# Pair interactions staged as one full Gram per batch tile and read back as strided chunks: Gram products, DRAM staging, chunk tables, dense rows and weight loads

A Trainium2 kernel in raw Bass, reviewed for correctness before it was run.

## The reference

~~~python
import numpy as np
import jax
import jax.numpy as jnp
def _softmax(x, axis=-1):
    return jax.nn.softmax(x, axis=axis)
def _gelu(x):
    return jax.nn.gelu(x, approximate=True)
def _silu(x):
    return jax.nn.silu(x)
def _sigmoid(x):
    return jax.nn.sigmoid(x)
def _layernorm(x, axis=-1, eps=1e-05):
    m = jnp.mean(x, axis=axis, keepdims=True)
    v = jnp.var(x, axis=axis, keepdims=True)
    return (x - m) / jnp.sqrt(v + eps)
def _scatter_add(tgt, idx, src, axis=0):
    return tgt.at[idx].add(src)
def _segment_sum(src, seg, n):
    return jax.ops.segment_sum(src, seg, n)
kernel_name = 'mk_dlrm_tower_d1_rec_r8_4334e6'
def setup_inputs(seed: int=0):
    np.random.seed(seed)
    _w = jnp.asarray
    def _rec_inputs():
        import jax
        import jax.numpy as jnp
        _tk = jax.random.key(seed)
        dense_ctx = jax.random.normal(jax.random.fold_in(_tk, 190), (512, 16), jnp.float32)
        ids = jnp.stack([jax.random.randint(jax.random.fold_in(_tk, 200 + f), (512,), 0, v, jnp.int32) for f, v in enumerate([125000, 12500, 12500, 1250, 12500, 1000, 12500, 1250, 1250, 12500, 1000, 12500, 1000, 1250, 12500, 1250, 1250, 1250, 1250, 12500, 1250, 1250, 1250, 1000, 1000, 1000, 1250])], axis=1)
        tbl_0 = 0.05 * jax.random.normal(jax.random.fold_in(_tk, 500 + 0), (125000, 128), jnp.float32)
        tbl_1 = 0.05 * jax.random.normal(jax.random.fold_in(_tk, 500 + 1), (12500, 128), jnp.float32)
        tbl_2 = 0.05 * jax.random.normal(jax.random.fold_in(_tk, 500 + 2), (12500, 128), jnp.float32)
        tbl_3 = 0.05 * jax.random.normal(jax.random.fold_in(_tk, 500 + 3), (1250, 128), jnp.float32)
        tbl_4 = 0.05 * jax.random.normal(jax.random.fold_in(_tk, 500 + 4), (12500, 128), jnp.float32)
        tbl_5 = 0.05 * jax.random.normal(jax.random.fold_in(_tk, 500 + 5), (1000, 128), jnp.float32)
        tbl_6 = 0.05 * jax.random.normal(jax.random.fold_in(_tk, 500 + 6), (12500, 128), jnp.float32)
        tbl_7 = 0.05 * jax.random.normal(jax.random.fold_in(_tk, 500 + 7), (1250, 128), jnp.float32)
        tbl_8 = 0.05 * jax.random.normal(jax.random.fold_in(_tk, 500 + 8), (1250, 128), jnp.float32)
        tbl_9 = 0.05 * jax.random.normal(jax.random.fold_in(_tk, 500 + 9), (12500, 128), jnp.float32)
        tbl_10 = 0.05 * jax.random.normal(jax.random.fold_in(_tk, 500 + 10), (1000, 128), jnp.float32)
        tbl_11 = 0.05 * jax.random.normal(jax.random.fold_in(_tk, 500 + 11), (12500, 128), jnp.float32)
        tbl_12 = 0.05 * jax.random.normal(jax.random.fold_in(_tk, 500 + 12), (1000, 128), jnp.float32)
        tbl_13 = 0.05 * jax.random.normal(jax.random.fold_in(_tk, 500 + 13), (1250, 128), jnp.float32)
        tbl_14 = 0.05 * jax.random.normal(jax.random.fold_in(_tk, 500 + 14), (12500, 128), jnp.float32)
        tbl_15 = 0.05 * jax.random.normal(jax.random.fold_in(_tk, 500 + 15), (1250, 128), jnp.float32)
        tbl_16 = 0.05 * jax.random.normal(jax.random.fold_in(_tk, 500 + 16), (1250, 128), jnp.float32)
        tbl_17 = 0.05 * jax.random.normal(jax.random.fold_in(_tk, 500 + 17), (1250, 128), jnp.float32)
        tbl_18 = 0.05 * jax.random.normal(jax.random.fold_in(_tk, 500 + 18), (1250, 128), jnp.float32)
        tbl_19 = 0.05 * jax.random.normal(jax.random.fold_in(_tk, 500 + 19), (12500, 128), jnp.float32)
        tbl_20 = 0.05 * jax.random.normal(jax.random.fold_in(_tk, 500 + 20), (1250, 128), jnp.float32)
        tbl_21 = 0.05 * jax.random.normal(jax.random.fold_in(_tk, 500 + 21), (1250, 128), jnp.float32)
        tbl_22 = 0.05 * jax.random.normal(jax.random.fold_in(_tk, 500 + 22), (1250, 128), jnp.float32)
        tbl_23 = 0.05 * jax.random.normal(jax.random.fold_in(_tk, 500 + 23), (1000, 128), jnp.float32)
        tbl_24 = 0.05 * jax.random.normal(jax.random.fold_in(_tk, 500 + 24), (1000, 128), jnp.float32)
        tbl_25 = 0.05 * jax.random.normal(jax.random.fold_in(_tk, 500 + 25), (1000, 128), jnp.float32)
        tbl_26 = 0.05 * jax.random.normal(jax.random.fold_in(_tk, 500 + 26), (1250, 128), jnp.float32)
        _rk = jax.random.fold_in(_tk, 7)
        W_top1 = 0.0521996 * jax.random.normal(jax.random.fold_in(_tk, 801), (367, 512), jnp.float32)
        W_top2 = 0.0441942 * jax.random.normal(jax.random.fold_in(_tk, 802), (512, 256), jnp.float32)
        W_top3 = 0.0625 * jax.random.normal(jax.random.fold_in(_tk, 803), (256, 1), jnp.float32)
        b_top1 = jnp.zeros((512,), jnp.float32)
        b_top2 = jnp.zeros((256,), jnp.float32)
        return (dense_ctx, ids, tbl_0, tbl_1, tbl_2, tbl_3, tbl_4, tbl_5, tbl_6, tbl_7, tbl_8, tbl_9, tbl_10, tbl_11, tbl_12, tbl_13, tbl_14, tbl_15, tbl_16, tbl_17, tbl_18, tbl_19, tbl_20, tbl_21, tbl_22, tbl_23, tbl_24, tbl_25, tbl_26, W_top1, b_top1, W_top2, b_top2, W_top3)
    dense_ctx, ids, tbl_0, tbl_1, tbl_2, tbl_3, tbl_4, tbl_5, tbl_6, tbl_7, tbl_8, tbl_9, tbl_10, tbl_11, tbl_12, tbl_13, tbl_14, tbl_15, tbl_16, tbl_17, tbl_18, tbl_19, tbl_20, tbl_21, tbl_22, tbl_23, tbl_24, tbl_25, tbl_26, W_top1, b_top1, W_top2, b_top2, W_top3 = _rec_inputs()
    def _L0_rec_setup():
        import jax, jax.numpy as jnp
        import numpy as np
        NUM_FEATURES = 27
        EMBED_DIM = 128
        BATCH = 4096
        key = jax.random.key(seed)
        inputs = jax.random.normal(key, (BATCH, NUM_FEATURES, EMBED_DIM), dtype=jnp.float32)
        return {'inputs': inputs}
    _L0_rec_all = _L0_rec_setup()
    _L0_rec_in = {k: v for k, v in _L0_rec_all.items() if k in ()}
    del _L0_rec_all
    return {'dense_ctx': dense_ctx, 'ids': ids, 'tbl_0': tbl_0, 'tbl_1': tbl_1, 'tbl_2': tbl_2, 'tbl_3': tbl_3, 'tbl_4': tbl_4, 'tbl_5': tbl_5, 'tbl_6': tbl_6, 'tbl_7': tbl_7, 'tbl_8': tbl_8, 'tbl_9': tbl_9, 'tbl_10': tbl_10, 'tbl_11': tbl_11, 'tbl_12': tbl_12, 'tbl_13': tbl_13, 'tbl_14': tbl_14, 'tbl_15': tbl_15, 'tbl_16': tbl_16, 'tbl_17': tbl_17, 'tbl_18': tbl_18, 'tbl_19': tbl_19, 'tbl_20': tbl_20, 'tbl_21': tbl_21, 'tbl_22': tbl_22, 'tbl_23': tbl_23, 'tbl_24': tbl_24, 'tbl_25': tbl_25, 'tbl_26': tbl_26, 'W_top1': W_top1, 'b_top1': b_top1, 'W_top2': W_top2, 'b_top2': b_top2, 'W_top3': W_top3}
def reference(dense_ctx, ids, tbl_0, tbl_1, tbl_2, tbl_3, tbl_4, tbl_5, tbl_6, tbl_7, tbl_8, tbl_9, tbl_10, tbl_11, tbl_12, tbl_13, tbl_14, tbl_15, tbl_16, tbl_17, tbl_18, tbl_19, tbl_20, tbl_21, tbl_22, tbl_23, tbl_24, tbl_25, tbl_26, W_top1, b_top1, W_top2, b_top2, W_top3):
    import jax
    import jax.numpy as jnp
    def _L0_rec_ref(inputs):
        import jax, jax.numpy as jnp
        import numpy as np
        NUM_FEATURES = 27
        EMBED_DIM = 128
        BATCH = 4096
        interactions = jnp.einsum('bnd,bmd->bnm', inputs, inputs)
        n = inputs.shape[1]
        i, j = jnp.triu_indices(n, k=1)
        return interactions[:, i, j]
    e = jnp.stack([tbl_0[ids[:, 0]], tbl_1[ids[:, 1]], tbl_2[ids[:, 2]], tbl_3[ids[:, 3]], tbl_4[ids[:, 4]], tbl_5[ids[:, 5]], tbl_6[ids[:, 6]], tbl_7[ids[:, 7]], tbl_8[ids[:, 8]], tbl_9[ids[:, 9]], tbl_10[ids[:, 10]], tbl_11[ids[:, 11]], tbl_12[ids[:, 12]], tbl_13[ids[:, 13]], tbl_14[ids[:, 14]], tbl_15[ids[:, 15]], tbl_16[ids[:, 16]], tbl_17[ids[:, 17]], tbl_18[ids[:, 18]], tbl_19[ids[:, 19]], tbl_20[ids[:, 20]], tbl_21[ids[:, 21]], tbl_22[ids[:, 22]], tbl_23[ids[:, 23]], tbl_24[ids[:, 24]], tbl_25[ids[:, 25]], tbl_26[ids[:, 26]]], axis=1)
    z = _L0_rec_ref(e)
    z = z.reshape(z.shape[0], -1)
    h = jnp.concatenate([z, dense_ctx], axis=1)
    h = jnp.maximum(h @ W_top1 + b_top1, 0.0)
    h = jnp.maximum(h @ W_top2 + b_top2, 0.0)
    y = h @ W_top3
    return y
_drawn_inputs = setup_inputs
def setup_inputs(seed=0):
    import zlib
    import numpy as np
    out = dict(_drawn_inputs(seed))
    spreads = {'b_top1': (0.0, 0.1), 'b_top2': (0.0, 0.1)}
    factors = {}
    for name, (base, spread) in spreads.items():
        noise = np.random.default_rng([zlib.crc32(name.encode()), seed]).standard_normal(out[name].shape)
        drawn = base * np.exp(spread * noise) if base else spread * noise
        out[name] = jnp.asarray(drawn.astype(out[name].dtype))
    for name, factor in factors.items():
        out[name] = (out[name] * factor).astype(out[name].dtype)
    return out
~~~

## The kernel before

This version passed the check below.

~~~python
import concourse.bass as bass
from concourse import mybir
from contextlib import ExitStack
def dlrm_tower(nc, dense_rows, ids, picked_ids, gathered_tables, picked_tables,
               w1_chunks, b1_cols, w2, b2_cols, w3_cols, out):
    fp32 = mybir.dt.float32
    fp32r = mybir.dt.float32r
    i32 = mybir.dt.int32
    ALU = mybir.AluOpType
    ACT = mybir.ActivationFunctionType
    P = 128
    FG = len(gathered_tables) - 1
    FP, B = picked_ids.shape
    F = FG + FP
    D = gathered_tables[0].shape[1]
    T = B // P
    S = 2
    G = P // S
    H = 4 // S
    R = P // H
    Q = S * H
    GH = G // H
    QUADS = [list(range(f, min(f + 4, FG))) for f in range(0, FG, 4)]
    NQ = len(QUADS)
    def quad(t, q):
        return QUADS[q] + [FG] if t == T - 1 and q == NQ - 1 else QUADS[q]
    def looked_up(k):
        return B - P if k == FP - 1 else B
    GB = 16 // S
    GU = 2 * GB
    U = GH // GU
    J = F - 1
    DN = dense_rows.shape[0]
    NB = F // WIDTH
    NC = len(CHUNKS)
    PAIR_ROWS = [sum(WIDTH * (end - first) for b, first, end in chunk) for chunk in CHUNKS]
    ROWS = PAIR_ROWS[:NC - 1] + [PAIR_ROWS[NC - 1] + DN]
    N1 = w2.shape[0] // P
    N2 = w2.shape[1] // P
    ORDER = [0, 2, 1, 3]
    V = P
    CH = [t.shape[0] // V for t in picked_tables]
    CM = max(CH)
    WARM_UP = 14
    BY_ACT = [2 if chunks == min(CH) else 3 for chunks in CH]
    HOT_SPLIT = 3
    TABLES = 3
    PAUSE = 320
    SHORT = CH.count(min(CH))
    HELD = range(21, 21 + 4 * (FP - SHORT), 4)
    RING = 10
    DUE = [2, 3, 4, 5, 6, 7, 9, 10, 11]
    DURING_PICKS = len(DUE)
    BY_CHUNK = (0, T - 1)
    L1_SIGNALS = [0, N1, N1 + 2, N1 + 4]
    SP_READS = [(0, 1, 2), (0, 1, 2, 3), (0, 1, 2, 3), (0, 2)]
    ACT_READS = [(3,), (), (), (1,)]
    ctx = ExitStack()
    with ctx:
        def sb(name, shape, dt=fp32):
            return ctx.enter_context(nc.sbuf_tensor(name, shape, dt))
        def pb(name, shape, dt=fp32):
            return ctx.enter_context(nc.psum_tensor(name, shape, dt))
        def sem(name):
            return ctx.enter_context(nc.semaphore(name))
        ids_sb = sb("ids_sb", [P, T, FG + 1], i32)
        pick_ids = sb("pick_ids", [V, TABLES, B], i32)
        row_int = sb("row_int", [V, 2, CM], i32)
        row_no = sb("row_no", [V, 2, CM])
        table = sb("table", [V, TABLES, CM, D])
        parts = sb("parts", [V, 2, 2, CM, D], fp32r)
        hot = sb("hot", [V, 2, CM, B], fp32r)
        ident = sb("ident", [P, P])
        rows = sb("rows", [P, RING, 4, D])
        ET = sb("ET", [P, T, G, F, S])
        gram = sb("gram", [P, 2, S, F, GH])
        zT = sb("zT", [P, T, NC, P])
        w1_sb = sb("w1_sb", [P, NC, N1 * P])
        w2_sb = sb("w2_sb", [P, N1, N2 * P])
        w3_sb = sb("w3_sb", [P, N2])
        b1_sb = sb("b1_sb", [P, N1])
        b2_sb = sb("b2_sb", [P, N2])
        h1 = sb("h1", [P, N1, P])
        h2 = sb("h2", [P, N2, P])
        y_sb = table[0:1, 0, 0:B // D, :].rearrange("o a d -> o (a d)")
        pause = sb("pause", [P, PAUSE])
        psT = pb("psT", [P, 2, 4, P])
        psG = pb("psG", [P, 2, 2, 512])
        psH = pb("psH", [P, 2, 4, P])
        def h1_psum(t, n):
            return psG[:, n // 2, n % 2, 0:P] if t in BY_CHUNK else psH[:, n // 2, n % 2, :]
        def h2_psum(t, n):
            if t == 0:
                return psG[:, 0, 0, P * (n + 1):P * (n + 2)]
            return psH[:, n, 2, :] if t == T - 1 else psH[:, 0, 2 + n, :]
        def y_psum(t):
            if t == 0:
                return psG[0:1, 1, 0, P:2 * P]
            return psH[0:1, 0 if t == T - 1 else 1, 3, :]
        psP = psG[:, :, 0, :]
        psN = psH[:, 1, 0, 0:2 * CM].rearrange("p (x c) -> p x c", x=2)
        blocks = nc.dram_tensor("pair_blocks", (T, NB, S, G, WIDTH * GH), fp32, kind="Internal").ap()
        ids_in = sem("ids_in")
        banks_zero = sem("banks_zero")
        ident_zero = sem("ident_zero")
        ident_ready = sem("ident_ready")
        w1_in = sem("w1_in")
        w2_in = sem("w2_in")
        small_in = sem("small_in")
        dense_in = sem("dense_in")
        paused = sem("paused")
        gathered = [[sem(f"gathered_{t}_{q}") for q in range(NQ)] for t in range(T)]
        first_ids_in = sem("first_ids_in")
        pick_ids_in = [sem(f"pick_ids_in_{k}") for k in range(FP)]
        row_int_ready = sem("row_int_ready")
        row_no_ready = sem("row_no_ready")
        table_in = [sem(f"table_in_{k}") for k in range(FP)]
        distance_ready = sem("distance_ready")
        last_hot_ready = sem("last_hot_ready")
        half_hot_ready = sem("half_hot_ready")
        hot_ready = sem("hot_ready")
        high_ready = sem("high_ready")
        first_half_ready = sem("first_half_ready")
        low_ready = sem("low_ready")
        filled = sem("filled")
        picked = sem("picked")
        picked_out = sem("picked_out")
        et_dve = sem("et_dve")
        et_act = sem("et_act")
        multiplied = [sem(f"multiplied_{h}") for h in range(H)]
        gram_dve = sem("gram_dve")
        gram_act = sem("gram_act")
        last_block_out = [sem(f"last_block_out_{t}") for t in range(T)]
        other_blocks_out = [sem(f"other_blocks_out_{t}") for t in range(T)]
        chunk_in = [[sem(f"chunk_in_{t}_{c}") for c in range(NC)] for t in range(T)]
        l1_done = sem("l1_done")
        l2_done = sem("l2_done")
        l3_done = sem("l3_done")
        h1_dve = sem("h1_dve")
        h1_act = sem("h1_act")
        h2_dve = sem("h2_dve")
        h2_act = sem("h2_act")
        y_ready = sem("y_ready")
        out_done = sem("out_done")
        def write_last_block(eng, t, s):
            eng.dma_start(blocks[t, NB - 1, s, :, :],
                          gram[s:P:S, t % 2, s, WIDTH * (NB - 1):F, :].rearrange("q j g -> q (j g)")
                          ).then_inc(last_block_out[t], 16)
        def write_other_blocks(eng, t, s):
            src = gram[s:P:S, t % 2, s, 0:WIDTH * (NB - 1), :]
            eng.dma_start(blocks[t, 0:NB - 1, s, :, :].rearrange("b q x -> q b x"),
                          src.rearrange("q (b j) g -> q b (j g)", b=NB - 1)).then_inc(other_blocks_out[t], 16)
        def wait_block_of(eng, t, c):
            if CHUNKS[c][0][0] == NB - 1:
                eng.wait_ge(last_block_out[t], 16 * S)
            else:
                eng.wait_ge(other_blocks_out[t], 16 * S)
        def wait_written(eng, t):
            eng.wait_ge(last_block_out[t], 16 * S)
            eng.wait_ge(other_blocks_out[t], 16 * S)
        def read_pairs(eng, t, c):
            r = 0
            for b, first, end in CHUNKS[c]:
                n = WIDTH * (end - first)
                src = blocks[t, b, :, :, :].rearrange("s (h i) x -> (s h) i x", h=H)[:, first:end, :]
                eng.dma_start(zT[r:r + n, t, c, :].rearrange("r (q g) -> r q g", q=Q),
                              src.rearrange("q i (j g) -> (i j) q g", g=GH)).then_inc(chunk_in[t][c], 16)
                r += n
        def row_number(k, c):
            return row_no[:, int(CH[k] != min(CH)), c:c + 1]
        BY_DVE = [n >= DURING_PICKS and n % 2 == 0 for n in range(T * NQ)]
        def wait_copied(eng, n):
            if sum(BY_DVE[:n]):
                eng.wait_ge(et_dve, sum(BY_DVE[:n]))
            if n - sum(BY_DVE[:n]):
                eng.wait_ge(et_act, n - sum(BY_DVE[:n]))
        def quad_views(n):
            fs = quad(*divmod(n, NQ))
            return (ET[:, n // NQ, :, fs[0]:fs[-1] + 1, :],
                    psT[:, n % 2, 0:len(fs), :].rearrange("d f (s g) -> d g f s", s=S))
        def unit_views(m, bank):
            t, u = divmod(m, U)
            g = GU * u + GB * bank
            return (gram[:, t % 2, :, :, g:g + GB].rearrange("p s j g -> p g j s"),
                    psG[:, m % 2, bank, 0:GB * S * F].rearrange("p (g j s) -> p g j s", j=F, s=S))
        def units(t):
            return [("unit", U * t + u) for u in range(U)]
        def quads(a, b):
            return [("quad", n) for n in range(a, b)]
        def mlp(t):
            return [("layer1", t), ("layer2", t), ("layer2_end", t)]
        steps = quads(9, 10) + units(0) + [("write", 0), ("unit", U)] + quads(10, 12) + [("unit", U + 1), ("read", 0), ("write", 1)]
        steps += units(2) + [("write", 2)] + quads(12, 13) + mlp(0) + quads(13, 14)
        steps += [("layer1", 1), ("layer3", 0), ("layer2", 1), ("layer2_end", 1)] + quads(14, 16) + [("layer3", 1)]
        steps += units(3) + [("write", 3)]
        steps += mlp(2) + [("read", T - 1), ("layer3", T - 2), ("chunk", 0), ("chunk", 1), ("chunk", 2),
                           ("chunk", 3), ("relu1", T - 1), ("layer2", T - 1), ("layer3", T - 1)]
        block = ctx.enter_context(nc.Block())
        @block.sync
        def _(sp):
            sp.dma_start(ids_sb[:, :, :], ids).then_inc(ids_in, 16)
            for k in range(FP):
                if k >= TABLES:
                    sp.wait_ge(hot_ready, 2 * (k - TABLES + 1))
                    sp.wait_ge(last_hot_ready, k - TABLES + 1)
                if k == 0:
                    sp.dma_start(pick_ids[:, 0, B // 2:B], picked_ids[0, B // 2:B].partition_broadcast(V)).then_inc(pick_ids_in[0], 16)
                else:
                    sp.dma_start(pick_ids[:, k % TABLES, :], picked_ids[k].partition_broadcast(V)
                                 ).then_inc(pick_ids_in[k], 16)
                if k >= TABLES:
                    sp.wait_ge(low_ready, k - TABLES + 1)
                sp.dma_start(table[:, k % TABLES, 0:CH[k], :],
                             picked_tables[k].rearrange("(p c) d -> p c d", c=CH[k])).then_inc(table_in[k], 16)
            sp.dma_start(w1_sb[:, :, :], w1_chunks).then_inc(w1_in, 16)
            sp.dma_start(zT[PAIR_ROWS[NC - 1]:ROWS[NC - 1], :, NC - 1, :],
                         dense_rows.rearrange("k (t p) -> k t p", p=P)).then_inc(dense_in, 16)
            sp.dma_start(w2_sb[:, :, :], w2.rearrange("(k p) n -> p k n", p=P)).then_inc(w2_in, 16)
            sp.dma_start(b1_sb[:, :], b1_cols).then_inc(small_in, 16)
            sp.dma_start(b2_sb[:, :], b2_cols).then_inc(small_in, 16)
            sp.dma_start(w3_sb[:, :], w3_cols).then_inc(small_in, 16)
            for t in range(T):
                sp.wait_ge(gram_dve, U * (t + 1))
                sp.wait_ge(gram_act, U * (t + 1))
                write_last_block(sp, t, 0)
                write_other_blocks(sp, t, 0)
                for c in SP_READS[t]:
                    wait_block_of(sp, t, c)
                    read_pairs(sp, t, c)
            sp.wait_ge(y_ready, T)
            sp.dma_start(out.rearrange("b o -> o b"), y_sb[:, :]).then_inc(out_done, 16)
            sp.wait_ge(out_done, 16)
        @block.gpsimd
        def _(pool):
            pool.memset(ident[:, :], 0.0).then_inc(ident_zero, 1)
            pool.wait_ge(ident_zero, 1)
            pool.affine_select(out=ident[:, :], in_=ident[:, :], compare_op=ALU.not_equal, fill=1.0, base=0,
                               pattern=[[-1, P]], channel_multiplier=1).then_inc(ident_ready, 1)
            for x, chunks in enumerate((min(CH), max(CH))):
                pool.iota(row_int[:, x, :], pattern=[[1, CM]], base=0, channel_multiplier=chunks
                          ).then_inc(row_int_ready, 1)
            pool.wait_ge(row_int_ready, 2)
            pool.wait_ge(ids_in, 16)
            def write_scratch(pauses):
                if pauses:
                    pool.wait_ge(paused, pauses)
                pool.memset(pause[:, :], 0.0).then_inc(paused, 1)
                return pauses + 1
            pauses = 0
            number = 0
            for n in range(T * NQ):
                t, q = divmod(n, NQ)
                if n >= RING:
                    pool.wait_ge(filled, n - RING + 1)
                for x, f in enumerate(quad(t, q)):
                    if number in HELD:
                        pool.wait_ge(hot_ready, 2 * (SHORT + HELD.index(number) + 1))
                        pauses = write_scratch(pauses)
                    pool.indirect_dma_start(
                        out=rows[:, n % RING, x, :], out_offset=None, in_=gathered_tables[f],
                        in_offset=bass.IndirectOffsetOnAxis(ap=ids_sb[:, t, f:f + 1], axis=0),
                    ).then_inc(gathered[t][q], 16)
                    number += 1
                    if x == len(quad(t, q)) - 1 and number < HELD[0]:
                        pauses = write_scratch(pauses)
            wait_block_of(pool, T - 1, 3)
            read_pairs(pool, T - 1, 3)
        @block.tensor
        def _(pe):
            def transposes(n):
                t, q = divmod(n, NQ)
                pe.wait_ge(gathered[t][q], 16 * len(quad(t, q)))
                if n >= 2:
                    wait_copied(pe, n - 1)
                for x, f in enumerate(quad(t, q)):
                    last = pe.transpose(psT[:, n % 2, x, :], rows[:, n % RING, x, :], ident[:, :])
                last.then_inc(filled, 1)
            def pick(k):
                if k >= 2:
                    pe.wait_ge(picked_out, k - 1)
                for x, ready in enumerate((high_ready, low_ready)):
                    if k == 0 and x == 0:
                        pe.wait_ge(first_half_ready, 1)
                    else:
                        pe.wait_ge(ready, k + 1)
                    for c in range(CH[k]):
                        if k == 0 and x == 0 and c == CH[k] // 2:
                            pe.wait_ge(high_ready, 1)
                        if k == 0 and x == 0 and c == 0:
                            pe.wait_ge(half_hot_ready, 1)
                        if x == 0:
                            own = CH[k] - BY_ACT[k]
                            if c < own:
                                pe.wait_ge(hot_ready, 2 * k + (1 if c < HOT_SPLIT else 2))
                            else:
                                pe.wait_ge(last_hot_ready, k + 1)
                        last = pe.matmul(psP[:, k % 2, 0:looked_up(k)], parts[:, k % 2, x, c, :], hot[:, k % 2, c, 0:looked_up(k)],
                                         start=x == 0 and c == 0, stop=x == 1 and c == CH[k] - 1)
                last.then_inc(picked, 1)
            def product_unit(m):
                t, u = divmod(m, U)
                if u == 0:
                    wait_copied(pe, NQ * (t + 1))
                if m == 0:
                    pe.wait_ge(picked_out, FP)
                    pe.wait_ge(banks_zero, 1)
                for bank in range(2):
                    if m >= 2:
                        pe.wait_ge(gram_act if bank else gram_dve, m - 1)
                    for x in range(GB):
                        for h in range(H):
                            group = ET[:, t, GH * h + GU * u + GB * bank + x, :, :].rearrange("d f s -> d (f s)")
                            last = pe.matmul(psG[R * h:R * h + S * J, m % 2, bank, S * F * x:S * F * (x + 1)],
                                             group[:, 0:S * J], group, start=True, stop=True)
                            if x == GB - 1:
                                last.then_inc(multiplied[h], 1)
            def layer1(t):
                for c in range(NC):
                    pe.wait_ge(chunk_in[t][c], 16 * len(CHUNKS[c]))
                if t > 1:
                    pe.wait_ge(y_ready, t)
                for n in range(N1):
                    for c in range(NC):
                        last = pe.matmul(h1_psum(t, n), w1_sb[0:ROWS[c], c, P * n:P * (n + 1)],
                                         zT[0:ROWS[c], t, c, :], start=c == 0, stop=c == NC - 1)
                    if n % 2 == 1:
                        last.then_inc(l1_done, 1)
            def layer1_chunk(t, c):
                products = U * (T if t == T - 1 else T - 1)
                if c == 0 and t == 0:
                    pe.wait_ge(w1_in, 16)
                    pe.wait_ge(dense_in, 16)
                pe.wait_ge(chunk_in[t][c], 16 * len(CHUNKS[c]))
                for n in ORDER if c == NC - 1 else range(N1):
                    if c == 0:
                        pe.wait_ge(gram_act if n % 2 else gram_dve, products - 1 + n // 2)
                    last = pe.matmul(h1_psum(t, n), w1_sb[0:ROWS[c], c, P * n:P * (n + 1)],
                                     zT[0:ROWS[c], t, c, :], start=c == 0, stop=c == NC - 1)
                    if c == NC - 1:
                        last.then_inc(l1_done, 1)
            def layer2(t, outputs):
                if t == 0:
                    pe.wait_ge(w2_in, 16)
                if t not in BY_CHUNK:
                    pe.wait_ge(h1_dve, 2 * (t + 1))
                    order = [(k, n) for n in outputs for k in range(N1)]
                else:
                    order = [(k, n) for n in outputs for k in ORDER]
                first, end = order[0][0], order[-1][0]
                for k, n in order:
                    pe.wait_ge(h1_dve if k < 2 else h1_act, 2 * t + 1 + k % 2)
                    last = pe.matmul(h2_psum(t, n), w2_sb[:, k, P * n:P * (n + 1)], h1[:, k, :],
                                     start=k == first, stop=k == end)
                    if k == end:
                        last.then_inc(l2_done, 1)
            def layer3(t):
                if t == 0:
                    pe.wait_ge(small_in, 48)
                elif t < T - 1:
                    pe.wait_ge(y_ready, t)
                for k in range(N2):
                    if k == 1 and t == T - 1:
                        pe.wait_ge(h2_act, 1)
                    else:
                        pe.wait_ge(h2_dve, N2 * t + k + 1)
                    last = pe.matmul(y_psum(t), w3_sb[:, k:k + 1], h2[:, k, :], start=k == 0, stop=k == N2 - 1)
                last.then_inc(l3_done, 1)
            pe.wait_ge(ident_ready, 1)
            for x in range(WARM_UP):
                pe.matmul(psH[:, 0, 0, :], ident[:, :], ident[:, :], start=True, stop=True)
            for x in range(FP):
                pick(x)
                for n in range(DURING_PICKS):
                    if DUE[n] == x:
                        transposes(n)
            for step, x in steps:
                if step == "unit":
                    product_unit(x)
                elif step == "quad":
                    transposes(x)
                elif step == "layer1" and x in BY_CHUNK:
                    for c in range(NC):
                        layer1_chunk(x, c)
                elif step == "layer1":
                    layer1(x)
                elif step == "layer2":
                    layer2(x, range(1 if x < T - 1 else N2))
                elif step == "layer2_end":
                    layer2(x, range(1, N2))
                elif step == "layer3":
                    layer3(x)
                elif step == "chunk":
                    layer1_chunk(T - 1, x)
        @block.vector
        def _(dve):
            def quad_copy(n):
                if BY_DVE[n]:
                    dve.wait_ge(filled, n + 1)
                    dve.tensor_copy(*quad_views(n)).then_inc(et_dve, 1)
            def first_hot():
                shape = [V, HOT_SPLIT, B // 2]
                numbers = psN[:, 0, 0:HOT_SPLIT].unsqueeze(2).to_broadcast(shape)
                dve.wait_ge(first_ids_in, 16)
                dve.tensor_tensor(hot[:, 0, 0:HOT_SPLIT, 0:B // 2], pick_ids[:, 0, 0:B // 2].unsqueeze(1).to_broadcast(shape),
                                  numbers, ALU.is_equal).then_inc(half_hot_ready, 1)
                dve.wait_ge(pick_ids_in[0], 16)
                dve.tensor_tensor(hot[:, 0, 0:HOT_SPLIT, B // 2:B], pick_ids[:, 0, B // 2:B].unsqueeze(1).to_broadcast(shape),
                                  numbers, ALU.is_equal).then_inc(hot_ready, 1)
            def make_hot(k):
                dve.wait_ge(pick_ids_in[k], 16)
                if k >= 2:
                    dve.wait_ge(picked, k - 1)
                own = CH[k] - BY_ACT[k]
                for first, end in ((0, HOT_SPLIT), (HOT_SPLIT, own))[k == 0:]:
                    many = looked_up(k)
                    shape = [V, end - first, many]
                    numbers = psN[:, int(CH[k] != min(CH)), first:end]
                    dve.tensor_tensor(hot[:, k % 2, first:end, 0:many], pick_ids[:, k % TABLES, 0:many].unsqueeze(1).to_broadcast(shape),
                                      numbers.unsqueeze(2).to_broadcast(shape), ALU.is_equal).then_inc(hot_ready, 1)
            def split_low(k):
                dve.wait_ge(high_ready, k + 1)
                dve.tensor_tensor(parts[:, k % 2, 1, 0:CH[k], :], table[:, k % TABLES, 0:CH[k], :],
                                  parts[:, k % 2, 0, 0:CH[k], :], ALU.subtract).then_inc(low_ready, 1)
            def unit_copies(m):
                if m // U >= 2:
                    wait_written(dve, m // U - 2)
                for h in range(H):
                    dve.wait_ge(multiplied[h], 2 * m + 1)
                dve.tensor_copy(*unit_views(m, 0)).then_inc(gram_dve, 1)
            def relu1(t):
                for n in range(2):
                    dve.wait_ge(l1_done, L1_SIGNALS[t] + 1 + (2 * n if t in BY_CHUNK else 0))
                    dve.tensor_scalar(h1[:, n, :], h1_psum(t, n), b1_sb[:, n:n + 1], 0.0, ALU.add, ALU.max
                                      ).then_inc(h1_dve, 1)
            def relu2(t):
                if t < T - 1:
                    dve.wait_ge(l2_done, N2 * (t + 1))
                else:
                    dve.wait_ge(l2_done, N2 * t + 1)
                for n in range(N2 if t < T - 1 else 1):
                    dve.tensor_scalar(h2[:, n, :], h2_psum(t, n), b2_sb[:, n:n + 1], 0.0, ALU.add, ALU.max
                                      ).then_inc(h2_dve, 1)
            def take_y(t):
                dve.wait_ge(l3_done, t + 1)
                dve.tensor_copy(y_sb[:, P * t:P * (t + 1)], y_psum(t)).then_inc(y_ready, 1)
            dve.memset(psG[:, :, 1, :], 0.0).then_inc(banks_zero, 1)
            dve.wait_ge(row_no_ready, 2)
            first_hot()
            for k in range(FP):
                make_hot(k)
                split_low(k)
            dve.wait_ge(small_in, 48)
            for step, x in steps:
                if step == "unit":
                    unit_copies(x)
                elif step == "quad":
                    quad_copy(x)
                elif step in ("layer1", "relu1"):
                    relu1(x)
                elif step == "layer2_end" or step == "layer2" and x == T - 1:
                    relu2(x)
                elif step == "layer3":
                    take_y(x)
        @block.scalar
        def _(act):
            def quad_copy(n):
                if not BY_DVE[n]:
                    act.wait_ge(filled, n + 1)
                    act.copy(*quad_views(n)).then_inc(et_act, 1)
            def pick_copy(k):
                act.wait_ge(picked, k + 1)
                tiles = looked_up(k) // P
                act.copy(ET[:, 0:tiles, :, F - 1 - k, :], psP[:, k % 2, 0:P * tiles].rearrange("d (t s g) -> d t g s", t=tiles, s=S)
                         ).then_inc(picked_out, 1)
            def split_high(k):
                act.wait_ge(table_in[k], 16)
                if k >= 2:
                    act.wait_ge(picked, k - 1)
                half = CH[k] // 2
                if k == 0:
                    act.copy(parts[:, k % 2, 0, 0:half, :], table[:, k % TABLES, 0:half, :]).then_inc(first_half_ready, 1)
                    act.copy(parts[:, k % 2, 0, half:CH[k], :], table[:, k % TABLES, half:CH[k], :]).then_inc(high_ready, 1)
                else:
                    act.copy(parts[:, k % 2, 0, 0:CH[k], :], table[:, k % TABLES, 0:CH[k], :]).then_inc(high_ready, 1)
            def make_last_hot(k):
                if k == 0:
                    act.wait_ge(first_ids_in, 16)
                act.wait_ge(pick_ids_in[k], 16)
                chunks = range(CH[k] - BY_ACT[k], CH[k])
                for c in chunks:
                    act.activation(hot[:, k % 2, c, 0:looked_up(k)], pick_ids[:, k % TABLES, 0:looked_up(k)], ACT.Abs, bias=row_number(k, c),
                                   scale=-1.0).then_inc(distance_ready, 1)
                act.wait_ge(distance_ready, sum(BY_ACT[:k + 1]))
                last = hot[:, k % 2, chunks[0]:CH[k], 0:looked_up(k)]
                act.activation(last, last, ACT.Relu, bias=1.0, scale=-1.0).then_inc(last_hot_ready, 1)
            def unit_copies(m):
                if m // U >= 2:
                    wait_written(act, m // U - 2)
                for h in range(H):
                    act.wait_ge(multiplied[h], 2 * m + 2)
                act.copy(*unit_views(m, 1)).then_inc(gram_act, 1)
            def write_half(t):
                act.wait_ge(gram_dve, U * (t + 1))
                act.wait_ge(gram_act, U * (t + 1))
                write_last_block(act, t, 1)
                write_other_blocks(act, t, 1)
            def read_half(t):
                for c in ACT_READS[t]:
                    wait_block_of(act, t, c)
                    read_pairs(act, t, c)
            def relu1(t):
                for n in range(2, 4):
                    act.wait_ge(l1_done, L1_SIGNALS[t] + 2 + (2 * (n - 2) if t in BY_CHUNK else 0))
                    act.activation(h1[:, n, :], h1_psum(t, n), ACT.Relu, bias=b1_sb[:, n:n + 1]).then_inc(h1_act, 1)
            def last_relu2():
                act.wait_ge(l2_done, N2 * T)
                act.activation(h2[:, 1, :], h2_psum(T - 1, 1), ACT.Relu, bias=b2_sb[:, 1:2]).then_inc(h2_act, 1)
            act.dma_start(pick_ids[:, 0, 0:B // 2], picked_ids[0, 0:B // 2].partition_broadcast(V)).then_inc(first_ids_in, 16)
            act.wait_ge(row_int_ready, 2)
            act.copy(row_no[:, :, :], row_int[:, :, :]).then_inc(row_no_ready, 1)
            act.copy(psN, row_int[:, :, :]).then_inc(row_no_ready, 1)
            act.wait_ge(row_no_ready, 2)
            split_high(0)
            make_last_hot(0)
            for x in range(FP):
                if x + 1 < FP:
                    split_high(x + 1)
                    make_last_hot(x + 1)
                pick_copy(x)
                for n in range(DURING_PICKS):
                    if DUE[n] == x:
                        quad_copy(n)
            act.wait_ge(small_in, 48)
            for step, x in steps:
                if step == "unit":
                    unit_copies(x)
                elif step == "quad":
                    quad_copy(x)
                elif step == "write":
                    write_half(x)
                elif step == "read":
                    read_half(x)
                elif step in ("layer1", "relu1"):
                    relu1(x)
                elif step == "layer2" and x == T - 1:
                    last_relu2()
def feature_order(sizes, picked):
    by_size = sorted(range(len(sizes)), key=lambda f: (-sizes[f], f))
    gather, pick = by_size[:-picked], by_size[-picked:]
    return gather, pick[::-1]
def chunk_rows(features, n_dense):
    n = len(features)
    def pair(i, j):
        a, b = sorted((features[i], features[j]))
        return a * n - a * (a + 1) // 2 + b - a - 1 if i < j else -1
    chunks = [[pair(i, j) for b, first, end in chunk for i in range(first, end)
               for j in range(WIDTH * b, WIDTH * (b + 1))] for chunk in CHUNKS]
    chunks[-1] += [n * (n - 1) // 2 + x for x in range(n_dense)]
    return [c + [-1] * (128 - len(c)) for c in chunks]
PICKED = 12
WIDTH = 9
CHUNKS = [[(2, 0, 14)], [(1, 0, 14)], [(0, 0, 8), (1, 14, 17)], [(2, 14, 26)]]
def kernel(**inputs):
    import numpy as np
    import concourse.bacc as bacc
    from concourse.bass_utils import run_bass_kernel_spmd
    def columns(v):
        return np.ascontiguousarray(np.asarray(v).reshape(-1, 128).T)
    ids = np.asarray(inputs["ids"])
    n_dense = inputs["dense_ctx"].shape[1]
    gather, pick = feature_order([inputs[f"tbl_{f}"].shape[0] for f in range(ids.shape[1])], PICKED)
    w1 = np.asarray(inputs["W_top1"])
    w1_chunks = np.zeros((128, len(CHUNKS), w1.shape[1]), w1.dtype)
    for c, chunk in enumerate(chunk_rows(gather + pick[::-1], n_dense)):
        for p, row in enumerate(chunk):
            if row >= 0:
                w1_chunks[p, c] = w1[row]
    gathered = gather + pick[-1:]
    arrays = {
        "in_dense": np.ascontiguousarray(np.asarray(inputs["dense_ctx"]).T),
        "in_ids": np.ascontiguousarray(ids[:, gathered].reshape(-1, 128, len(gathered)).transpose(1, 0, 2)),
        "in_picked_ids": np.ascontiguousarray(ids[:, pick].T),
        "in_w1": w1_chunks,
        "in_b1": columns(inputs["b_top1"]),
        "in_w2": np.ascontiguousarray(inputs["W_top2"]),
        "in_b2": columns(inputs["b_top2"]),
        "in_w3": columns(inputs["W_top3"]),
    }
    for f in gather + pick:
        table = np.asarray(inputs[f"tbl_{f}"])
        if f in pick:
            table = np.concatenate([table, np.zeros((-len(table) % 128, table.shape[1]), table.dtype)])
        arrays[f"in_tbl_{f}"] = np.ascontiguousarray(table)
    nc = bacc.Bacc("TRN2", target_bir_lowering=False, num_devices=1)
    aps = {name: nc.dram_tensor(name, a.shape, mybir.dt.from_np(a.dtype), kind="ExternalInput").ap()
           for name, a in arrays.items()}
    out = nc.dram_tensor("out_y", (ids.shape[0], 1), mybir.dt.float32, kind="ExternalOutput").ap()
    dlrm_tower(nc, aps["in_dense"], aps["in_ids"], aps["in_picked_ids"],
               [aps[f"in_tbl_{f}"] for f in gathered], [aps[f"in_tbl_{f}"] for f in pick],
               aps["in_w1"], aps["in_b1"], aps["in_w2"], aps["in_b2"], aps["in_w3"], out)
    r = run_bass_kernel_spmd(nc, [arrays], core_ids=[0])
    return r.results[0]["out_y"]
~~~

## The change

The products now cover all 27 features on both sides, so each batch tile's Gram goes to DRAM as one contiguous matrix per sample half. Because 27 is -1 modulo 7, reading the flattened Gram with steps of 7 and 28 picks every unordered feature pair exactly once. That packs 351 pairs and 16 dense rows into three contraction chunks instead of four, which shortens layer 1. The dense rows and biases load early, and the two large weight loads wait until DVE's one-hot work is done.

~~~diff
--- before.py
+++ after.py
@@ -28,14 +28,14 @@
         return B - P if k == FP - 1 else B
     GB = 16 // S
     GU = 2 * GB
     U = GH // GU
-    J = F - 1
     DN = dense_rows.shape[0]
-    NB = F // WIDTH
     NC = len(CHUNKS)
-    PAIR_ROWS = [sum(WIDTH * (end - first) for b, first, end in chunk) for chunk in CHUNKS]
-    ROWS = PAIR_ROWS[:NC - 1] + [PAIR_ROWS[NC - 1] + DN]
+    PAIR_ROWS = [sum(end - first for step, offset, first, end in chunk) for chunk in CHUNKS]
+    DENSE_IN = 2
+    DH = DN // DENSE_IN
+    ROWS = [n + (DH if c < DENSE_IN else 0) for c, n in enumerate(PAIR_ROWS)]
     N1 = w2.shape[0] // P
     N2 = w2.shape[1] // P
     ORDER = [0, 2, 1, 3]
     V = P
@@ -52,10 +52,11 @@
     DUE = [2, 3, 4, 5, 6, 7, 9, 10, 11]
     DURING_PICKS = len(DUE)
     BY_CHUNK = (0, T - 1)
     L1_SIGNALS = [0, N1, N1 + 2, N1 + 4]
-    SP_READS = [(0, 1, 2), (0, 1, 2, 3), (0, 1, 2, 3), (0, 2)]
-    ACT_READS = [(3,), (), (), (1,)]
+    SP_READS = [(0, 1), (0, 1, 2), (0, 1, 2), (0,)]
+    ACT_READS = [(2,), (), (), (1,)]
+    POOL_READS = (2,)
     ctx = ExitStack()
     with ctx:
         def sb(name, shape, dt=fp32):
             return ctx.enter_context(nc.sbuf_tensor(name, shape, dt))
@@ -98,9 +99,9 @@
                 return psG[0:1, 1, 0, P:2 * P]
             return psH[0:1, 0 if t == T - 1 else 1, 3, :]
         psP = psG[:, :, 0, :]
         psN = psH[:, 1, 0, 0:2 * CM].rearrange("p (x c) -> p x c", x=2)
-        blocks = nc.dram_tensor("pair_blocks", (T, NB, S, G, WIDTH * GH), fp32, kind="Internal").ap()
+        grams = nc.dram_tensor("pair_grams", (T, S, G, F * GH), fp32, kind="Internal").ap()
         ids_in = sem("ids_in")
         banks_zero = sem("banks_zero")
         ident_zero = sem("ident_zero")
         ident_ready = sem("ident_ready")
@@ -129,10 +130,9 @@
         et_act = sem("et_act")
         multiplied = [sem(f"multiplied_{h}") for h in range(H)]
         gram_dve = sem("gram_dve")
         gram_act = sem("gram_act")
-        last_block_out = [sem(f"last_block_out_{t}") for t in range(T)]
-        other_blocks_out = [sem(f"other_blocks_out_{t}") for t in range(T)]
+        gram_out = [sem(f"gram_out_{t}") for t in range(T)]
         chunk_in = [[sem(f"chunk_in_{t}_{c}") for c in range(NC)] for t in range(T)]
         l1_done = sem("l1_done")
         l2_done = sem("l2_done")
         l3_done = sem("l3_done")
@@ -141,31 +141,21 @@
         h2_dve = sem("h2_dve")
         h2_act = sem("h2_act")
         y_ready = sem("y_ready")
         out_done = sem("out_done")
-        def write_last_block(eng, t, s):
-            eng.dma_start(blocks[t, NB - 1, s, :, :],
-                          gram[s:P:S, t % 2, s, WIDTH * (NB - 1):F, :].rearrange("q j g -> q (j g)")
-                          ).then_inc(last_block_out[t], 16)
-        def write_other_blocks(eng, t, s):
-            src = gram[s:P:S, t % 2, s, 0:WIDTH * (NB - 1), :]
-            eng.dma_start(blocks[t, 0:NB - 1, s, :, :].rearrange("b q x -> q b x"),
-                          src.rearrange("q (b j) g -> q b (j g)", b=NB - 1)).then_inc(other_blocks_out[t], 16)
-        def wait_block_of(eng, t, c):
-            if CHUNKS[c][0][0] == NB - 1:
-                eng.wait_ge(last_block_out[t], 16 * S)
-            else:
-                eng.wait_ge(other_blocks_out[t], 16 * S)
+        def write_gram(eng, t, s):
+            eng.dma_start(grams[t, s, :, :], gram[s:P:S, t % 2, s, :, :].rearrange("q j g -> q (j g)")
+                          ).then_inc(gram_out[t], 16)
         def wait_written(eng, t):
-            eng.wait_ge(last_block_out[t], 16 * S)
-            eng.wait_ge(other_blocks_out[t], 16 * S)
+            eng.wait_ge(gram_out[t], 16 * S)
         def read_pairs(eng, t, c):
             r = 0
-            for b, first, end in CHUNKS[c]:
-                n = WIDTH * (end - first)
-                src = blocks[t, b, :, :, :].rearrange("s (h i) x -> (s h) i x", h=H)[:, first:end, :]
+            for step, offset, first, end in CHUNKS[c]:
+                n = end - first
+                src = grams[t, :, :, :].rearrange("s (h i) x -> (s h) (i x)", h=H)
+                src = src[:, 0:step * GH * end].rearrange("q (m k g) -> k m q g", k=step, g=GH)
                 eng.dma_start(zT[r:r + n, t, c, :].rearrange("r (q g) -> r q g", q=Q),
-                              src.rearrange("q i (j g) -> (i j) q g", g=GH)).then_inc(chunk_in[t][c], 16)
+                              src[offset, first:end, :, :]).then_inc(chunk_in[t][c], 16)
                 r += n
         def row_number(k, c):
             return row_no[:, int(CH[k] != min(CH)), c:c + 1]
         BY_DVE = [n >= DURING_PICKS and n % 2 == 0 for n in range(T * NQ)]
@@ -193,9 +183,9 @@
         steps += units(2) + [("write", 2)] + quads(12, 13) + mlp(0) + quads(13, 14)
         steps += [("layer1", 1), ("layer3", 0), ("layer2", 1), ("layer2_end", 1)] + quads(14, 16) + [("layer3", 1)]
         steps += units(3) + [("write", 3)]
         steps += mlp(2) + [("read", T - 1), ("layer3", T - 2), ("chunk", 0), ("chunk", 1), ("chunk", 2),
-                           ("chunk", 3), ("relu1", T - 1), ("layer2", T - 1), ("layer3", T - 1)]
+                           ("relu1", T - 1), ("layer2", T - 1), ("layer3", T - 1)]
         block = ctx.enter_context(nc.Block())
         @block.sync
         def _(sp):
             sp.dma_start(ids_sb[:, :, :], ids).then_inc(ids_in, 16)
@@ -211,22 +201,24 @@
                 if k >= TABLES:
                     sp.wait_ge(low_ready, k - TABLES + 1)
                 sp.dma_start(table[:, k % TABLES, 0:CH[k], :],
                              picked_tables[k].rearrange("(p c) d -> p c d", c=CH[k])).then_inc(table_in[k], 16)
+                if k == TABLES - 1:
+                    for c in range(DENSE_IN):
+                        sp.dma_start(zT[PAIR_ROWS[c]:ROWS[c], :, c, :],
+                                     dense_rows[DH * c:DH * (c + 1), :].rearrange("k (t p) -> k t p", p=P)).then_inc(dense_in, 16)
+                    sp.dma_start(b1_sb[:, :], b1_cols).then_inc(small_in, 16)
+                    sp.dma_start(b2_sb[:, :], b2_cols).then_inc(small_in, 16)
+                    sp.dma_start(w3_sb[:, :], w3_cols).then_inc(small_in, 16)
+            sp.wait_ge(hot_ready, 2 * FP)
             sp.dma_start(w1_sb[:, :, :], w1_chunks).then_inc(w1_in, 16)
-            sp.dma_start(zT[PAIR_ROWS[NC - 1]:ROWS[NC - 1], :, NC - 1, :],
-                         dense_rows.rearrange("k (t p) -> k t p", p=P)).then_inc(dense_in, 16)
             sp.dma_start(w2_sb[:, :, :], w2.rearrange("(k p) n -> p k n", p=P)).then_inc(w2_in, 16)
-            sp.dma_start(b1_sb[:, :], b1_cols).then_inc(small_in, 16)
-            sp.dma_start(b2_sb[:, :], b2_cols).then_inc(small_in, 16)
-            sp.dma_start(w3_sb[:, :], w3_cols).then_inc(small_in, 16)
             for t in range(T):
                 sp.wait_ge(gram_dve, U * (t + 1))
                 sp.wait_ge(gram_act, U * (t + 1))
-                write_last_block(sp, t, 0)
-                write_other_blocks(sp, t, 0)
+                write_gram(sp, t, 0)
+                wait_written(sp, t)
                 for c in SP_READS[t]:
-                    wait_block_of(sp, t, c)
                     read_pairs(sp, t, c)
             sp.wait_ge(y_ready, T)
             sp.dma_start(out.rearrange("b o -> o b"), y_sb[:, :]).then_inc(out_done, 16)
             sp.wait_ge(out_done, 16)
@@ -262,10 +254,11 @@
                     ).then_inc(gathered[t][q], 16)
                     number += 1
                     if x == len(quad(t, q)) - 1 and number < HELD[0]:
                         pauses = write_scratch(pauses)
-            wait_block_of(pool, T - 1, 3)
-            read_pairs(pool, T - 1, 3)
+            wait_written(pool, T - 1)
+            for c in POOL_READS:
+                read_pairs(pool, T - 1, c)
         @block.tensor
         def _(pe):
             def transposes(n):
                 t, q = divmod(n, NQ)
@@ -309,10 +302,10 @@
                         pe.wait_ge(gram_act if bank else gram_dve, m - 1)
                     for x in range(GB):
                         for h in range(H):
                             group = ET[:, t, GH * h + GU * u + GB * bank + x, :, :].rearrange("d f s -> d (f s)")
-                            last = pe.matmul(psG[R * h:R * h + S * J, m % 2, bank, S * F * x:S * F * (x + 1)],
-                                             group[:, 0:S * J], group, start=True, stop=True)
+                            last = pe.matmul(psG[R * h:R * h + S * F, m % 2, bank, S * F * x:S * F * (x + 1)],
+                                             group, group, start=True, stop=True)
                             if x == GB - 1:
                                 last.then_inc(multiplied[h], 1)
             def layer1(t):
                 for c in range(NC):
@@ -328,9 +321,9 @@
             def layer1_chunk(t, c):
                 products = U * (T if t == T - 1 else T - 1)
                 if c == 0 and t == 0:
                     pe.wait_ge(w1_in, 16)
-                    pe.wait_ge(dense_in, 16)
+                    pe.wait_ge(dense_in, 16 * DENSE_IN)
                 pe.wait_ge(chunk_in[t][c], 16 * len(CHUNKS[c]))
                 for n in ORDER if c == NC - 1 else range(N1):
                     if c == 0:
                         pe.wait_ge(gram_act if n % 2 else gram_dve, products - 1 + n // 2)
@@ -501,13 +494,12 @@
                 act.copy(*unit_views(m, 1)).then_inc(gram_act, 1)
             def write_half(t):
                 act.wait_ge(gram_dve, U * (t + 1))
                 act.wait_ge(gram_act, U * (t + 1))
-                write_last_block(act, t, 1)
-                write_other_blocks(act, t, 1)
+                write_gram(act, t, 1)
             def read_half(t):
+                wait_written(act, t)
                 for c in ACT_READS[t]:
-                    wait_block_of(act, t, c)
                     read_pairs(act, t, c)
             def relu1(t):
                 for n in range(2, 4):
                     act.wait_ge(l1_done, L1_SIGNALS[t] + 2 + (2 * (n - 2) if t in BY_CHUNK else 0))
@@ -551,16 +543,16 @@
 def chunk_rows(features, n_dense):
     n = len(features)
     def pair(i, j):
         a, b = sorted((features[i], features[j]))
-        return a * n - a * (a + 1) // 2 + b - a - 1 if i < j else -1
-    chunks = [[pair(i, j) for b, first, end in chunk for i in range(first, end)
-               for j in range(WIDTH * b, WIDTH * (b + 1))] for chunk in CHUNKS]
-    chunks[-1] += [n * (n - 1) // 2 + x for x in range(n_dense)]
+        return a * n - a * (a + 1) // 2 + b - a - 1
+    chunks = [[pair(*divmod(step * m + offset, n)) for step, offset, first, end in chunk for m in range(first, end)]
+              for chunk in CHUNKS]
+    for c in range(2):
+        chunks[c] += [n * (n - 1) // 2 + x for x in range(n_dense // 2 * c, n_dense // 2 * (c + 1))]
     return [c + [-1] * (128 - len(c)) for c in chunks]
 PICKED = 12
-WIDTH = 9
-CHUNKS = [[(2, 0, 14)], [(1, 0, 14)], [(0, 0, 8), (1, 14, 17)], [(2, 14, 26)]]
+CHUNKS = [[(7, 1, 0, 104), (28, 7, 0, 13)], [(7, 2, 0, 104), (28, 7, 13, 26)], [(7, 3, 0, 104), (28, 14, 0, 13)]]
 def kernel(**inputs):
     import numpy as np
     import concourse.bacc as bacc
     from concourse.bass_utils import run_bass_kernel_spmd
~~~

## The check

The check is the build for the chip, then a run in the instruction-level simulator with its race detector on. The run must end, and the outputs must be finite and agree with the reference within bounds. The ways it can end:

A. it passes
B. a data race: two accesses to the same memory (SBUF, PSUM or DRAM) that nothing orders, a PSUM bank conflict among them
C. a semaphore race: a wait that different increments can meet, or an increment or clear that is not ordered with a wait and can change what the wait sees
D. deadlock or hang: instructions wait on each other for ever, whether the build finds the cycle, the simulator stops, or the run times out
E. NaN or inf turns up in an output or on the way
F. wrong values: finite, but they differ from the reference by more than the check allows
G. a read of memory that was never written or still holds another tile's data, or an access out of bounds
H. the build refuses the kernel: no space, an operand or instruction that the hardware rules do not allow, or a check of the builder such as low-precision accumulation
I. the chip stops the program with an error

## The review, before the run

Constants: F=27, FG=15, FP=12, T=4, S=2, H=2, G=64, GH=32, Q=4, GB=8, U=2, NC=3.

**Pair selection (least trusted).** The flat index is 27i+j, which is congruent to j−i modulo 7. There are 729 entries, so residues 1 to 6 hold 104 each. Residues 1, 2 and 3 take each pair with a nonzero residue once, in one order: 312 pairs. Residue 0 leaves 39 pairs, with differences 7, 14 and 21.
- `28m+7` for m=0..19 gives (m, m+7). For m=20 it is 567=(21,0), and for m=25 it is 707=(26,5), so m=20..25 are the difference-21 pairs.
- `28m+14` for m=0..12 gives (m, m+14).
- The total is 312+26+13=351, with no diagonal entry. `pair(*divmod(...))` sorts, so mirrored entries find the right weight row.

**DRAM addressing.** `write_gram` stores partition `2*(32h+i)+s` as row 32h+i, with 27·32=864 contiguous floats. `"s (h i) x -> (s h) (i x)"` has mergeable strides: 55296=2·27648, and 864 for i. The slice ends at 728·32=23296, below 27648. Splitting as `(m k g)` gives element (step·m+k)·32+g, which equals (27i+j)·32+g. The `(s h) g` column order matches sample s·64+h·32+g in `quad_views`. Source and destination are both [n,4,32].

**Rows i=26.** The mirrored reads need them, and the product now writes `R*h:R*h + S*F`, 54 partitions from 0 or 64. The columns reach 8·54=432 of 512. Partitions 54–63 and 118–127 are still read by the copies. They hold the `banks_zero` memset or earlier 128-partition matmul results, so they are initialised and finite. No selected pair uses them.

**Chunk rows.** `PAIR_ROWS` is 117 three times, and `ROWS` is [125,125,117]. Dense rows land at 117:125 of chunks 0 and 1, eight each. `chunk_rows` appends weights 351+0..7 and 351+8..15 at the same positions. The matmuls read only `0:ROWS[c]`.

**Semaphores.**
- `gram_out[t]` gets 16 from SP and 16 from Activation; every reader waits for 32. DVE and ACT wait for it before reusing `gram` slot t%2.
- Each chunk has two DMAs, and PE waits `16 * len(CHUNKS[c])`=32.
- Readers are complete: t=0 is SP 0,1 and ACT 2; t=1,2 are SP 0,1,2; t=3 is SP 0, ACT 1 and Pool 2.
- `dense_in` reaches 32 and `small_in` reaches 48. Both waits take the full total.
- `l1_done` still signals on the last chunk, c=2. The step list drops ("chunk", 3), so `L1_SIGNALS` holds.

**Deadlock.** `hot_ready` totals 24: `first_hot` adds one and `make_hot(0)` one, and each later k adds two. So `sp.wait_ge(hot_ready, 2 * FP)` can be met. Nothing in the pick phase needs w1 or w2. The small loads are issued before this wait. SP's wait for ACT's Gram half depends on the Gram copies and on the steps that stand before that write in ACT's order, and ACT's ("write", 0) precedes its ("read", 0).

**Races.** The dense write to `zT` uses partitions disjoint from the pair reads. `grams` has a separate region for each t. All reads of a tile follow both writes. `y_sb` aliases `table` as before, ordered through the last splits. `h1_psum` reuse of `psG` keeps its waits on `gram_dve` and `gram_act`.

**Build and space.** `w1_sb` and `zT` shrink, and PSUM stays at eight banks. Nothing remaining uses `WIDTH`, `NB`, `J` or the old semaphores. The 27648-element DRAM step is smaller than the existing 32768-element step in the w2 load.

**Numerics.** Mirrored products sum the same 128 terms in fp32, so accuracy is unchanged.

Chances: A 92%, B 2%, C 1%, D 1%, E 0.5%, F 2%, G 0.5%, H 1%, I 0%.

Forecast: A

## The result

The version passed the check. It also gave the right result on a Trainium2 chip.

## Why

The result is a pass, with the right result also on a Trainium2 chip. No run with a part left out is shown, so each reason below rests on the code, and every slip is marked "not run".

**Pair table.** `grams` holds entry (i, j) at flat index 27i+j. Since 28 is a multiple of 7, that index is j−i modulo 7.
- Residues 1, 2 and 3 take each pair whose difference is not a multiple of 7 in exactly one order: 3·104=312.
- `28m+7` gives (m, m+7) for m=0..19. For m=20..25 it gives 567=(21,0) up to 707=(26,5), the six pairs of difference 21.
- `28m+14` for m=0..12 gives thirteen pairs, ending at 350=(12,26).
- 312+26+13=351, and diagonal entries, which are multiples of 28, are never selected.

Host and device walk the same `CHUNKS`: `pair(*divmod(step * m + offset, n))` and `src[offset, first:end, :, :]`. A different order on one side would have paired values with other weight rows: finite and wrong (not run).

**The last Gram row.** Mirrored order needs row 26: residue 1 with m=103 is 722=(26,20). The change to `psG[R * h:R * h + S * F, ...]` supplies it on partitions 52 and 53 of each half. Keeping `S * J` would have left memset zeros or older matmul results there, which a finiteness test accepts (not run). Eight groups of 54 columns make 432, inside one 512-column bank.

**Addressing.** One half `h` of one sample half `s` occupies 32·864=27648 floats. Rows 27 to 31 are padding, and valid data ends at 27·864=23328. The longest slice of either step ends at 728·32=23296, so no read reaches the padding. `(m k g)` lands on (27i+j)·32+g.

**Staging order.** SP and Activation each add 16 to `gram_out[t]`, and each reader passes `eng.wait_ge(gram_out[t], 16 * S)`, which is 32. The DVE and ACT copies make the same wait before reusing slot `t % 2`. A wait for 16 could have been met by a mixture of the two DMAs' completions (not run). In Activation's order `("write", 0)` stands before `("read", 0)`, so it does not wait for a half it has yet to issue.

**Chunks.** Each chunk is two DMAs of 104 and 13 rows, and the tensor engine waits `16 * len(CHUNKS[c])`, or 32. Every tile has chunks 0, 1 and 2 read exactly once: SP, SP, ACT for t=0; all SP for t=1 and 2; SP, ACT, Pool for t=3.

**Dense rows and weights.** Dense rows fill partitions 117 to 124 of chunks 0 and 1, disjoint from pair rows 0 to 116. `chunk_rows` appends eight dense weights to each of those chunks. The wait `16 * DENSE_IN` needs both DMAs.

**The late weight load.** `sp.wait_ge(hot_ready, 2 * FP)` needs 24. `first_hot` and `make_hot(0)` give one each and eleven later tables give two each. It stands after all table and id loads in SP's code, and no one-hot step needs `w1_sb` or `w2_sb`, so the count is reached. A target of 25 would have hung (not run).

**Not settled.** The check's bounds are not printed. Embeddings have spread 0.05, so one pair value is about 0.0025·√128≈0.028, beside dense values near 1. The output might tolerate a single missing pair; the enumeration of 351 distinct pairs, rather than the pass, shows that none is missing. Which part, if any, made the kernel faster is not shown.

## On a chip

The Trainium skill's page "DMA: Bandwidth & Descriptors" says that DMAs on the same engine are not ordered and that only the full semaphore count means the data has landed. The code waits for the full 32 before it reads `grams` or a chunk, and the reported chip run gave the right result, which does not cover every possible timing.

## The review in hindsight

The review forecast A and was right. The deciding step was the arithmetic under "Pair selection": the residue classes, the turn of `28m+7` from (m, m+7) into mirrored difference-21 pairs at m=20, and the total of 351 without a diagonal entry.

It then tied that to the device with "The mirrored reads need them, and the product now writes `R*h:R*h + S*F`", so the table change and the wider product were checked as one. The semaphore totals of 32, 32 and 24 closed the ordering and hang suspicions by counting. No real flaw is seen in these steps.

## What to carry to other kernels

When a change picks index pairs by strided reads of a flattened matrix, enumerate the flat indices by residue, including where they wrap into the next row, and check count, duplicates and diagonal. Then check that every row the new indices reach is really produced, since a row unused before may now be read. When several DMAs in flight together share a completion semaphore, require the sum of all their increments, and when a load moves behind a new wait, count that semaphore's total over all trips.
